# A change to a kernel

A Trainium2 kernel in raw Bass. Each change is traced through the code before it is run; then its result is given, and at the end why.

## The inputs

The reference program's inputs, by name, type and shape:

~~~text
L0_attn_hidden_states: float32 [8, 512, 256]
L0_attn_Wq: float32 [256, 384]
L0_attn_Wk: float32 [256, 384]
L0_attn_Wv: float32 [256, 384]
L0_attn_Wa: float32 [256, 6]
L0_attn_Wb: float32 [256, 6]
L0_attn_Wg: float32 [256, 384]
L0_attn_Wo: float32 [384, 256]
L0_attn_conv_q: float32 [384, 4]
L0_attn_conv_k: float32 [384, 4]
L0_attn_conv_v: float32 [384, 4]
L0_attn_rms_w: float32 [64]
L0_ffn_centroids: float32 [16, 256]
L0_ffn_gate_bias: float32 [16]
L0_ffn_wg_s: float32 [256, 256]
L0_ffn_wu_s: float32 [256, 256]
L0_ffn_wd_s: float32 [256, 256]
L0_ffn_wg: float32 [16, 256, 128]
L0_ffn_wu: float32 [16, 256, 128]
L0_ffn_wd: float32 [16, 128, 256]
L1_attn_W_K: float32 [16, 128, 256]
L1_attn_W_Q: float32 [16, 128, 256]
L1_attn_W_V: float32 [16, 128, 256]
L1_attn_W_O: float32 [256, 2048]
L1_ffn_lut: float32 [16]
L1_ffn_gate_idx: int32 [688, 256]
L1_ffn_up_idx: int32 [688, 256]
L1_ffn_down_idx: int32 [256, 688]
~~~

## The kernel

This version passes the check below. Parts that the changes do not touch are left out, as marked.

~~~python
from contextlib import ExitStack
import math
import numpy as np
import concourse.bass as bass
from concourse import mybir
ALU = mybir.AluOpType
ACT = mybir.ActivationFunctionType
F32 = mybir.dt.float32
F32R = mybir.dt.float32r
BF16 = mybir.dt.bfloat16
I32 = mybir.dt.int32
AX_X = mybir.AxisListType.X
P = 128
NB, T, D = 8, 512, 256
NT = T // P
KD = D // P
HEADS0, PAIRS = 6, 32
HALF = HEADS0 * PAIRS // 2
TAPS = 4
EPS = 1e-5
NEXP, NSHARED = 16, 2
NE = NEXP + NSHARED
SHARED_RATIO = 0.1
NH, DH = 16, 128
NPAIR = NH // 2
QUADS = NH // 4 - 1
SCALE = 1.0 / math.sqrt(DH)
NEG = -1e10
INTER = 688
INTER_PAD = -(-INTER // P) * P
NM = INTER_PAD // P
LUTN = 16
FW = KD * INTER_PAD * 2 + NM * D
LC = FW // NB
TWO_PI = 2 * math.pi
ROUND = 1.5 * 2.0 ** 23
PI_HI = 6.28125
PI_LO = TWO_PI - PI_HI
PI_MAX = 3.1415925
RSQRT_SEED = float(0x5F3759DF)
START = 1
LUT_STEPS = 2
LN_LINKS = 14
L0_LINKS = 50
RC_LINKS = 19
def two_layer_program(nc, x_in, w0, wab, cw, invf, rmsw, wo0, cent, gbias, wexp, iota16, lutk, wpair, fidx, lut, out):
    ctx = ExitStack()
    with ctx:
        def sb(name, shape, dt=F32):
            return ctx.enter_context(nc.sbuf_tensor(name, shape, dt))
        def sem(name):
            return ctx.enter_context(nc.semaphore(name))
        x1 = nc.dram_tensor("x1_between_stages", [NB + 1, T, D], F32, kind="Internal").ap()
        bank = [ctx.enter_context(nc.psum_tensor(f"bank{i}", [P, 512], F32)) for i in range(8)]
# ... lines 55 to 68 left out
        def sb1(name, shape, dt=F32):
            return stage1.enter_context(nc.sbuf_tensor(name, shape, dt))
        hT = sb1("hT", [P, KD, T])
        headsum = sb1("headsum", [HALF, 3])
        w0s = sb1("w0s", [P, KD, 6, 2, HALF])
# ... lines 74 to 93 left out
        def split1(name, shape):
            return [sb1(f"{name}_{part}", shape, F32R) for part in ("high", "low")]
        hm2 = split1("hm2", [P, KD, T])
        wgu2 = [split1(f"wgu2{i}", [P, 2 * D]) for i in range(2)]
        wdn2 = [split1(f"wdn2{i}", [P, D]) for i in range(2)]
        act2 = [split1(f"act2{i}", [P, T]) for i in range(2)]
        wgu = [sb1(f"wgu{i}", [P, 2 * D]) for i in range(2)]
        wdn = [sb1(f"wdn{i}", [P, D]) for i in range(2)]
        aff = sb1("aff", [P, NT, NEXP])
        bia = sb1("bia", [P, NT, NEXP])
        r1 = sb1("r1", [P, NT, NEXP])
        r2 = sb1("r2", [P, NT, NEXP])
        m1 = sb1("m1", [P, NT])
        pick = sb1("pick", [P, NT, NEXP])
        mask = sb1("mask", [P, NT, NE])
        sg = [sb1(f"sg{i}", [P, T]) for i in range(2)]
        act = [sb1(f"act{i}", [P, T]) for i in range(2)]
        stage1.close()
        def split(name, shape):
            return [sb(f"{name}_{part}", shape, F32R) for part in ("high", "low")]
        fw2 = split("fw2", [P, FW])
        h2 = split("h2", [P, KD, T])
        f2 = split("f2", [P, KD, T])
        wraw = [sb(f"wraw{i}", [P, 6 * D]) for i in range(2)]
        wraw_o = [sb(f"wraw_o{i}", [P, 2, D]) for i in range(2)]
        wqk2 = [split(f"wqk{i}", [P, 2, KD, DH]) for i in range(2)]
        wv2 = [split(f"wv{i}", [P, KD, 2 * DH]) for i in range(2)]
        wo2 = [split(f"wo{i}", [P, D]) for i in range(2)]
        q2 = split("q2", [P, T])
        k2 = split("k2", [P, T])
        v2 = [split(f"v2{i}", [P, NT, 2, DH]) for i in range(2)]
        pr = sb("pr", [P, NT, T])
        p2 = split("p2", [P, 3, T])
        z2 = split("z2", [P, T])
        negmax = sb("negmax", [P, NT])
        rsum = sb("rsum", [P, NT])
        rinv = sb("rinv", [P, NT])
        fsg = [sb(f"fsg{i}", [P, T]) for i in range(2)]
        ft = [sb(f"ft{i}", [P, T]) for i in range(2)]
        fa2 = split("fa2", [P, NM, T])
        def ffn_weights(part):
            w = fw2[part]
            return (w[:, 0:KD * INTER_PAD].rearrange("p (k n) -> p k n", k=KD),
                    w[:, KD * INTER_PAD:2 * KD * INTER_PAD].rearrange("p (k n) -> p k n", k=KD),
                    w[:, 2 * KD * INTER_PAD:].rearrange("p (m n) -> p m n", m=NM))
        s_const = sem("consts_loaded")
        s_made = sem("consts_made")
        s_made2 = sem("consts_selected")
        s_setup = sem("setup_by_vector")
        s_set = sem("setup_chain")
        s_pad = sem("extra_batch_stored")
        s_x0 = sem("x_loaded_stage1")
        s_x0free = sem("x_taken_stage1")
        s_x1 = sem("x_loaded_stage2")
        s_x1free = sem("x_taken_stage2")
        s_st1 = sem("x1_stored")
        s_st2 = sem("out_stored")
        s_kept1 = sem("residual_stored_stage1")
        s_xn = [sem(f"ln{n}_normalised") for n in range(4)]
        s_hTp = [sem(f"ln{n}_transposed") for n in range(4)]
        s_hTa = [sem(f"ln{n}_copied_by_scalar") for n in range(4)]
        s_hTv = [sem(f"ln{n}_copied_by_vector") for n in range(4)]
        s_lnc = [sem(f"ln{n}_chain") for n in range(4)]
        s_xdone = [sem(f"sublayer{n}_added") for n in range(4)]
        s_pv = sem("l0_projected_for_vector")
        s_pa = sem("l0_projected_for_scalar")
        s_cv = sem("l0_conv_done")
        s_ga = sem("l0_gates_read")
        s_gate = sem("l0_alpha_beta_tanh")
        s_ab = sem("l0_alpha_beta")
        s_rng = sem("l0_angle_reduced")
        s_abs = sem("l0_angle_abs")
        s_trig = sem("l0_sin_cos")
        s_scan = sem("l0_scanned")
        s_sq = sem("l0_squares")
        s_ms = sem("l0_square_sums")
        s_re = sem("l0_rms_spread")
        s_rT = sem("l0_rms_transposed")
        s_y = sem("l0_gated")
        s_o0 = sem("l0_out_product")
        s_l0 = sem("l0_chain")
        s_lg = sem("router_logits")
        s_lgc = sem("router_logits_clamped")
        s_ex = sem("router_exp")
        s_mask = sem("router_mask")
        s_rc = sem("router_chain")
        s_w = [sem(f"expert_gate_up_weights{i}") for i in range(2)]
        s_wd = [sem(f"expert_down_weights{i}") for i in range(2)]
        s_wgh = sem("expert_gate_up_weights_high")
        s_wgl = sem("expert_gate_up_weights_split")
        s_wdh = sem("expert_down_weights_high")
        s_wdl = sem("expert_down_weights_split")
        s_mh = sem("moe_input_high")
        s_ml = sem("moe_input_split")
        s_ah = sem("expert_activation_high")
        s_al = sem("expert_activation_split")
        s_gu = sem("expert_gate_product")
        s_up = sem("expert_up_product")
        s_silu = sem("expert_silu")
        s_act = sem("expert_activation")
        s_dn = sem("expert_down_product")
        s_acc = sem("expert_added")
        s_facc = sem("ffn_weights_moved")
        s_fidx = sem("ffn_indices_loaded")
        s_lut = sem("lut_chain")
        s_wr = [sem(f"head_weights_loaded{i}") for i in range(2)]
        s_wro = [sem(f"out_weights_loaded{i}") for i in range(2)]
        s_wrv = [sem(f"v_weights_loaded{i}") for i in range(2)]
        s_wqh = sem("head_qk_weights_high")
        s_wvh = sem("pair_v_weights_high")
        s_wv = sem("pair_v_weights_split")
        s_woh = sem("head_out_weights_high")
        s_wq = sem("head_qk_weights_split")
        s_wo = sem("head_out_weights_split")
        s_q = sem("q_product")
# ... lines 209 to 237 left out
        CONST_DMAS = 11
        block = ctx.enter_context(nc.Block())
        def rows(ap):
            return ap.rearrange("(n p) d -> p n d", p=P)
        SCORE_BANKS = ((0, 2), (1,), (3,))
        PROB_TILES = ((0,), (1, 3), (2,))
        PROB_COLS = (4 * P, 4 * P, 2 * P)
        def score(i):
            if i == 0:
                return bank[2][:, 3 * P:4 * P]
            return bank[{2: 2, 1: 3, 3: 4}[i]][:, 0:(i + 1) * P]
        def prob_at(j):
            return ((0, 0), (1, 0), (2, 0), (1, 3 * P))[j]
        @block.sync
        def _(sp):
            for dst, src in ((w0s, w0), (wabs, wab), (cws, cw), (invfs, invf), (rmsws, rmsw), (wo0s, wo0),
                             (cents, cent), (gbiass, gbias), (iotas, iota16), (lutks, lutk), (luts, lut)):
                sp.dma_start(dst[:], src).then_inc(s_const, 16)
            sp.dma_start(x1[NB, :, :], x_in[0, :, :]).then_inc(s_pad, 16)
            def load_experts(b, i):
                for p in range(2):
                    w = wexp[bass.ds(2 * i + p, 1), :, :].rearrange("a p n -> (a p) n")
                    gate_up_w, down_w = w[:, 0:2 * D], w[:, 2 * D:]
                    sp.wait_ge(s_wgl, b * NE + 2 * i + (p - 1 + 2 * START))
                    sp.dma_start(wgu[p][:], gate_up_w).then_inc(s_w[p], 16)
                    sp.wait_ge(s_wdl, b * NE + 2 * i + (p - 1 + 2 * START))
                    sp.dma_start(wdn[p][:], down_w).then_inc(s_wd[p], 16)
            sp.dma_start(xin[:], rows(x_in[0, :, :])).then_inc(s_x0, 16)
            with sp.Fori(0, NB) as b:
                indices = fidx[bass.ds(b, 1), :, :].rearrange("a p n -> (a p) n")
                sp.wait_ge(s_lut, LUT_STEPS * LUTN * b + START)
                sp.dma_start(fidxs[:], indices).then_inc(s_fidx, 16)
                load_experts(b, 0)
                next_x = rows(x_in[bass.ds(b + 1, 1), :, :].rearrange("a t d -> (a t) d"))
                sp.wait_ge(s_x0free, b + 1)
                sp.dma_start(xin[:], next_x).then_inc(s_x0, 16)
                with sp.Fori(1, NE // 2) as i:
                    load_experts(b, i)
            sp.wait_ge(s_st1, 16 * NB)
            sp.wait_ge(s_pad, 16)
            def pair_weights(p, w):
                return ((s_wr[p], wraw[p][:, 0:4 * D], w[:, 0:4 * D]),
                        (s_wrv[p], wraw[p][:, 4 * D:6 * D], w[:, 4 * D:6 * D]),
                        (s_wro[p], wraw_o[p][:].rearrange("p h d -> p (h d)"), w[:, 6 * D:]))
            def reload_pair(n, p, w):
                qk, v_, o = pair_weights(p, w)
                sp.wait_ge(s_wq, 2 * n - 2)
                sp.dma_start(qk[1], qk[2]).then_inc(qk[0], 16)
                sp.wait_ge(s_wv, n - 1)
                sp.dma_start(v_[1], v_[2]).then_inc(v_[0], 16)
                sp.wait_ge(s_wo, 2 * n - 2)
                sp.dma_start(o[1], o[2]).then_inc(o[0], 16)
            sp.dma_start(xin[:], rows(x1[0, :, :])).then_inc(s_x1, 16)
            for p in range(2):
                for loaded, dst, src in pair_weights(p, wpair[p]):
                    sp.dma_start(dst, src).then_inc(loaded, 16)
            with sp.Fori(0, NB) as b:
                next_x = rows(x1[bass.ds(b + 1, 1), :, :].rearrange("a t d -> (a t) d"))
                sp.wait_ge(s_x1free, b + 1)
                sp.dma_start(xin[:], next_x).then_inc(s_x1, 16)
                with sp.Fori(1, NPAIR // 2) as i:
                    for p in range(2):
                        reload_pair(b * NPAIR + 2 * i + p, p,
                                    wpair[bass.ds(2 * i + p, 1), :, :].rearrange("a p n -> (a p) n"))
                for p in range(2):
                    reload_pair(b * NPAIR + (NPAIR + p), p, wpair[p])
            for p in range(2):
                for loaded in (s_wr, s_wrv, s_wro):
                    sp.wait_ge(loaded[p], 16 * (NB * NPAIR // 2 + 1))
        @block.gpsimd
        def _(pool):
# ... lines 309 to 328 left out
            with pool.Fori(0, NB) as b:
                def low_gate_up(e, p):
                    pool.wait_ge(s_wgh, b * NE + e + 1)
                    pool.tensor_tensor(wgu2[p][1][:], wgu[p][:], wgu2[p][0][:].bitcast(F32), ALU.subtract
                                       ).then_inc(s_wgl, 1)
                def low_down(e, p):
                    pool.wait_ge(s_wdh, b * NE + e + 1)
                    pool.tensor_tensor(wdn2[p][1][:], wdn[p][:], wdn2[p][0][:].bitcast(F32), ALU.subtract
                                       ).then_inc(s_wdl, 1)
# ... lines 338 to 341 left out
                for e in range(LUTN):
# ... lines 343 to 347 left out
                    if e == 0:
                        pool.tensor_scalar(facc[:], fidxs[:], lutks[:, e:e + 1], luts[:, e:e + 1], ALU.is_equal,
                                           ALU.mult).then_inc(s_lut, LUT_STEPS)
                    else:
                        pool.tensor_scalar(ftmp[:], fidxs[:], lutks[:, e:e + 1], luts[:, e:e + 1], ALU.is_equal,
                                           ALU.mult).then_inc(s_lut, 1)
                        pool.wait_ge(s_lut, n + 1)
                        pool.tensor_tensor(facc[:], facc[:], ftmp[:], ALU.add).then_inc(s_lut, 1)
                for k in range(KD):
                    pool.wait_ge(s_mh, b * KD + k + 1)
                    pool.tensor_tensor(hm2[1][:, k, :], hT[:, k, :], hm2[0][:, k, :].bitcast(F32), ALU.subtract
                                       ).then_inc(s_ml, 1)
                low_down(1, 1)
                low_gate_up(2, 0)
                with pool.Fori(0, NE // 2 - 2) as i:
                    for c in range(2):
                        low_gate_up(2 * i + (c + 3), (c + 1) % 2)
                        low_down(2 * i + (c + 2), c)
                low_gate_up(NE - 1, 1)
                low_down(NE - 2, 0)
                low_down(NE - 1, 1)
                pool.wait_ge(s_acc, (b + 1) * NE + START)
                pool.dma_start(rows(x1[bass.ds(b, 1), :, :].rearrange("a t d -> (a t) d")), xr[:]).then_inc(s_st1, 16)
                pool.wait_ge(s_st1, b * 16 + 16)
                pool.sem_inc(s_kept1, 1)
            def low_qk_weights(g, e, r):
                high, low = (w[:].rearrange("p c k n -> p (c k n)") for w in wqk2[e])
                pool.wait_ge(s_wqh, g + 1)
                pool.tensor_tensor(low, wraw[r][:, 2 * e * D:2 * (e + 1) * D], high.bitcast(F32), ALU.subtract
                                   ).then_inc(s_wq, 1)
            def low_v_weights(n, r):
                high, low = (w[:].rearrange("p k n -> p (k n)") for w in wv2[r])
                pool.wait_ge(s_wvh, n + 1)
                pool.tensor_tensor(low, wraw[r][:, 4 * D:6 * D], high.bitcast(F32), ALU.subtract).then_inc(s_wv, 1)
            def low_out_weights(g, e, r):
                pool.wait_ge(s_woh, g + 1)
                pool.tensor_tensor(wo2[e][1][:], wraw_o[r][:, e, :], wo2[e][0][:].bitcast(F32), ALU.subtract
                                   ).then_inc(s_wo, 1)
            low_qk_weights(0, 0, 0)
            low_qk_weights(1, 1, 0)
            low_v_weights(0, 0)
            low_v_weights(1, 1)
            low_out_weights(0, 0, 0)
            with pool.Fori(0, NB * NH // 4) as i:
                for j in range(4):
                    low_out_weights(4 * i + (j + 1), (j + 1) % 2, (j + 1) // 2 % 2)
                    low_qk_weights(4 * i + (j + 2), j % 2, (j + 2) // 2 % 2)
                    if j % 2:
                        low_v_weights(2 * i + (j // 2 + 2), j // 2 % 2)
        @block.scalar
        def _(sc):
            sc.sem_inc(s_st2, 16)
            sc.wait_ge(s_made2, 5)
            def high(dst, src, done, scale=1.0):
                sc.activation(dst, src, ACT.Copy, scale=scale).then_inc(done, 1)
            def layer_norm_copy(n, b):
                sc.wait_ge(s_hTp[n], b + 1)
                sc.activation(hT[:, 0, :], bank[0][:], ACT.Copy).then_inc(s_hTa[n], 1)
            with sc.Fori(0, NB) as b:
                def high_gate_up(e, p, nload):
                    sc.wait_ge(s_w[p], nload * 16)
                    sc.wait_ge(s_up, b * NE + e - 1 + 2 * START)
                    high(wgu2[p][0][:], wgu[p][:], s_wgh)
                def high_down(e, p, nload):
                    sc.wait_ge(s_wd[p], nload * 16)
                    sc.wait_ge(s_dn, b * NE + e - 1 + 2 * START)
                    high(wdn2[p][0][:], wdn[p][:], s_wdh)
                def nload(i, c):
                    return b * (NE // 2) + (i + (c // 2 + 1))
                layer_norm_copy(0, b)
                high_gate_up(0, 0, nload(0, 0))
                high_gate_up(1, 1, nload(0, 1))
                high_down(0, 0, nload(0, 0))
                for hf in range(2):
                    for j, dst in enumerate((al, be, ge, go)):
                        sc.wait_ge(s_pa, b * 8 + hf * 4 + j + 1)
                        if j < 2:
                            sc.activation(dst[:, hf, :], bank[4 + j][0:HALF, :], ACT.Tanh, scale=0.5).then_inc(s_ga, 1)
                        else:
                            sc.activation(dst[:, hf, :], bank[4 + j][0:HALF, :], ACT.Silu).then_inc(s_ga, 1)
                    for j, dst in enumerate((al, be)):
                        sc.wait_ge(s_ga, b * 8 + hf * 4 + j + 1)
                        sc.activation(dst[:, hf, :], dst[:, hf, :], ACT.Copy, scale=0.5, bias=0.5
                                      ).then_inc(s_ab, 1)
                    sc.wait_ge(s_rng, b * 2 + hf + 1)
                    sc.activation(ab[:, hf, :], ang[:, hf, :], ACT.Abs).then_inc(s_abs, 1)
                    sc.activation(sn[:, hf, :], ang[:, hf, :], ACT.Sin)
                    sc.wait_ge(s_abs, b * 2 + hf + 1)
                    sc.activation(cs[:, hf, :], ab[:, hf, :], ACT.Sin, scale=-1.0, bias=half_pi[0:HALF, :]
                                  ).then_inc(s_trig, 1)
                for hf in range(2):
                    sc.wait_ge(s_scan, b * 2 + hf + 1)
                    sc.activation(sn[:, hf, :], oe[:, hf, :], ACT.Square)
                    sc.activation(cs[:, hf, :], oo[:, hf, :], ACT.Square).then_inc(s_sq, 1)
                layer_norm_copy(1, b)
                for k, copied in enumerate((s_hTa[1], s_hTv[1])):
                    sc.wait_ge(copied, b + 1)
                    high(hm2[0][:, k, :], hT[:, k, :], s_mh)
                sc.wait_ge(s_lgc, b + 1)
                sc.activation(aff[:], bia[:], ACT.Exp, scale=-1.0).then_inc(s_ex, 1)
                def silu_expert(e, p):
                    sc.wait_ge(s_gu, b * NE + e + 1)
                    sc.wait_ge(s_act, b * NE + e - 1 + 2 * START)
                    sc.activation(sg[p][:], bank[p][:], ACT.Silu).then_inc(s_silu, 1)
                def high_act(e, p):
                    sc.wait_ge(s_act, b * NE + e + 1 + 2 * START)
                    sc.wait_ge(s_dn, b * NE + e - 1 + 2 * START)
                    high(act2[p][0][:], act[p][:], s_ah)
# ... lines 456 to 474 left out
            def layer_norm_high(n, b, dst, bank0):
                sc.wait_ge(s_hTp[n], b + 1)
                for k in range(KD):
                    high(dst[0][:, k, :], bank[bank0 + k][:], s_hTa[n])
            def high_qk(g):
                sc.wait_ge(s_q, g + 1)
                high(q2[0][:], bank[0][:], s_qh, SCALE)
                sc.wait_ge(s_k, g + 1 + 2 * START)
                high(k2[0][:], bank[1][:], s_kh)
            def high_v(c, r, half, src):
                sc.wait_ge(s_v, c + 1 + 3 * START)
                high(v2[r][0][:, 2 * half:2 * half + 2].rearrange("p t h n -> p (t h n)"), src, s_vh)
            def high_qk_weights(g, e, r, nload):
                sc.wait_ge(s_wr[r], nload * 16)
                sc.wait_ge(s_k, g - 1 + 2 * START)
                high(wqk2[e][0][:].rearrange("p c k n -> p (c k n)"), wraw[r][:, 2 * e * D:2 * (e + 1) * D], s_wqh)
            def high_v_weights(n, r, nload):
                sc.wait_ge(s_wrv[r], nload * 16)
                sc.wait_ge(s_v, 2 * n - 2 + 3 * START)
                high(wv2[r][0][:].rearrange("p k n -> p (k n)"), wraw[r][:, 4 * D:6 * D], s_wvh)
            def high_out_weights(g, e, r, nload):
                sc.wait_ge(s_wro[r], nload * 16)
                sc.wait_ge(s_o, 2 * g - 2 + 3 * START)
                high(wo2[e][0][:], wraw_o[r][:, e, :], s_woh)
            def open_batch(b):
                layer_norm_high(2, b, h2, 0)
                high_qk(b * NH)
                high_v(b * NH, 0, 0, bank[5][:])
                high_v(b * NH + 1, 0, 1, bank[2][:])
# ... lines 504 to 513 left out
                def softmax(g):
                    for n, tiles in enumerate(SCORE_BANKS):
                        sc.wait_ge(s_mx, 3 * g + n + 1)
                        for i in tiles:
                            ins = sc.activation(pr[:, i, 0:(i + 1) * P], score(i), ACT.Exp, bias=negmax[:, i:i + 1],
                                                accum_out=rsum[:, i:i + 1])
                    ins.then_inc(s_e, 1)
                def high_probs(g):
                    for n in range(3):
                        sc.wait_ge(s_t, 3 * g + n + 1)
                        high(p2[0][:, n, 0:PROB_COLS[n]], bank[2 + n][:, 0:PROB_COLS[n]], s_ph)
                def high_z(g):
                    sc.wait_ge(s_z, g + 1)
                    high(z2[0][:], bank[0][:], s_zh)
                def head(i, j, last_pair=False, last=False):
                    g = b * NH + (4 * i + j)
                    def nload(pairs_on):
                        return b * (NPAIR // 2) + (i + (pairs_on // 2 + 1))
                    softmax(g)
                    if not last:
                        high_qk(g + 1)
                    on = (j + 1) // 2
                    high_out_weights(g + 1, (j + 1) % 2, on % 2, nload(on))
                    high_probs(g)
                    if not last_pair:
                        high_v(g + 2, (j // 2 + 1) % 2, j % 2, bank[5][:])
                    on = (j + 2) // 2
                    high_qk_weights(g + 2, j % 2, on % 2, nload(on))
                    if j % 2:
                        on = j // 2 + 2
                        high_v_weights(b * NPAIR + (2 * i + on), on % 2, nload(on))
                    high_z(g)
                with sc.Fori(0, QUADS) as i:
                    for j in range(4):
                        head(i, j)
                for j in range(4):
                    head(QUADS, j, last_pair=j >= 2, last=j == 3)
                open_batch(b + 1)
                layer_norm_high(3, b, f2, 3)
                def silu(m):
                    sc.wait_ge(s_fg, b * NM + m + 1)
                    if m >= 2:
                        sc.wait_ge(s_fm, b * NM + m - 1)
                    sc.activation(fsg[m % 2][:], bank[m % 2][:], ACT.Silu).then_inc(s_fs, 1)
                silu(0)
                for m in range(NM):
                    if m + 1 < NM:
                        silu(m + 1)
                    sc.wait_ge(s_fm, b * NM + m + 1)
                    high(fa2[0][:, m, :], ft[m % 2][:], s_fh)
                sc.wait_ge(s_xdone[3], b + 1 + START)
                sc.dma_start(rows(out[bass.ds(b, 1), :, :].rearrange("a t d -> (a t) d")), xr[:]).then_inc(s_st2, 16)
            sc.wait_ge(s_st2, 16 * NB + 16)
        @block.vector
        def _(ve_):
            v = ve_
            for s, n in ((s_acc, 1), (s_ob, 1), (s_xdone[3], 1), (s_act, 2), (s_al, 2), (s_facc, 1)):
                v.sem_inc(s, n * START)
            v.wait_ge(s_const, 16 * CONST_DMAS)
            v.memset(mask[:], SHARED_RATIO).then_inc(s_setup, 1)
            for k in range(KD):
                for j in range(2):
                    v.tensor_copy(wabr[:, k, j].rearrange("p h (a c) -> p (h a) c", c=PAIRS),
                                  wabs[:, k, j, :].unsqueeze(2).to_broadcast([P, HEADS0, PAIRS]))
            v.tensor_scalar(cws[:, 0], cws[:, 0], invfs[:, 0:1], -1.0, ALU.mult, ALU.mult)
            v.tensor_scalar(cws[:, 1], cws[:, 1], invfs[:, 0:1], None, ALU.mult).then_inc(s_setup, 1)
            v.wait_ge(s_setup, 2)
            def rsqrt(n, link, extra):
                link(v.tensor_scalar(ry[:, 0:n].bitcast(I32), va[:, 0:n].bitcast(I32), -0.5, RSQRT_SEED,
                                     ALU.mult, ALU.add))
                for _ in range(3):
                    link(v.tensor_tensor(rt[:, 0:n], ry[:, 0:n], ry[:, 0:n], ALU.mult))
                    link(v.scalar_tensor_tensor(rt[:, 0:n], rt[:, 0:n], -0.5, va[:, 0:n], ALU.mult, ALU.mult))
                    link(v.scalar_tensor_tensor(ry[:, 0:n], rt[:, 0:n], 1.5, ry[:, 0:n], ALU.add, ALU.mult))
            def layer_norm(n, b, src):
                done = [0]
                def link(ins):
                    done[0] += 1
                    ins.then_inc(s_lnc[n], 1)
                    v.wait_ge(s_lnc[n], b * LN_LINKS + done[0])
                for i in range(NT):
                    ins = v.bn_stats(stats[:, i, :], src[:, i, :])
                link(ins)
                v.tensor_tensor(mv[:, :, 0], stats[:, :, 1], stats[:, :, 4], ALU.add)
                v.tensor_tensor(rt[:, 0:NT], stats[:, :, 1], stats[:, :, 4], ALU.subtract)
                link(v.tensor_tensor(mv[:, :, 1], stats[:, :, 2], stats[:, :, 5], ALU.add))
                v.tensor_scalar(mv[:, :, 0], mv[:, :, 0], 0.5, None, ALU.mult)
                v.tensor_scalar(mv[:, :, 1], mv[:, :, 1], 1.0 / D, EPS, ALU.mult, ALU.add)
                link(v.tensor_tensor(rt[:, 0:NT], rt[:, 0:NT], rt[:, 0:NT], ALU.mult))
                link(v.scalar_tensor_tensor(va[:, 0:NT], rt[:, 0:NT], 0.25, mv[:, :, 1], ALU.mult, ALU.add))
                rsqrt(NT, link, 0)
                assert done[0] == LN_LINKS
                if n == 3:
                    v.wait_ge(s_hTp[2], b + 2)
                for i in range(NT):
                    ins = v.tensor_scalar(xn[:, i, :], src[:, i, :], mv[:, i, 0:1], ry[:, i:i + 1],
                                          ALU.subtract, ALU.mult)
                ins.then_inc(s_xn[n], 1)
            def layer_norm_copied(n, b):
                v.wait_ge(s_hTp[n], b + 1)
                v.tensor_copy(hT[:, 1, :], bank[1][:]).then_inc(s_hTv[n], 1)
            def layer_norm_low(n, b, dst, bank0):
                for k in range(KD):
                    v.wait_ge(s_hTa[n], b * KD + k + 1)
                    low(dst, bank[bank0 + k][:], s_hTv[n], lambda part: part[:, k, :])
            def low(parts, src, done, at=lambda part: part[:], scale=None):
                high_ = at(parts[0]).bitcast(F32)
                if scale is None:
                    v.tensor_tensor(at(parts[1]), src, high_, ALU.subtract).then_inc(done, 1)
                else:
                    v.scalar_tensor_tensor(at(parts[1]), src, scale, high_, ALU.mult, ALU.subtract).then_inc(done, 1)
            v.wait_ge(s_x0, 16)
            layer_norm(0, 0, xin)
            with v.Fori(0, NB) as b:
                layer_norm_copied(0, b)
                done = [0]
                def link(ins):
                    done[0] += 1
                    ins.then_inc(s_l0, 1)
                    v.wait_ge(s_l0, b * L0_LINKS + done[0])
                def conv_tile(n, dst, hf, quant, first):
                    v.wait_ge(s_pv, b * 8 + n + 1)
                    src = bank[n % 4][0:HALF, :]
                    tap = [cws[:, quant, hf, j:j + 1] for j in range(TAPS)]
                    d = dst[:, hf, :]
                    if first:
                        link(v.tensor_scalar(d, src, tap[TAPS - 1], None, ALU.mult))
                    else:
                        link(v.scalar_tensor_tensor(d, src, tap[TAPS - 1], d, ALU.mult, ALU.add))
                    for s in range(1, TAPS):
                        ins = v.scalar_tensor_tensor(d[:, s:T], src[:, 0:T - s], tap[TAPS - 1 - s], d[:, s:T],
                                                     ALU.mult, ALU.add)
                        if s < TAPS - 1:
                            link(ins)
                    ins.then_inc(s_cv, 1)
                    v.wait_ge(s_cv, b * 8 + n + 1)
                for hf in range(2):
                    conv_tile(4 * hf + 0, ang, hf, 0, True)
                    conv_tile(4 * hf + 1, ang, hf, 1, False)
                    a, n_ = ang[:, hf, :], turns[:, hf, :]
                    link(v.tensor_scalar(n_, a, 1.0 / TWO_PI, ROUND, ALU.mult, ALU.add))
                    link(v.tensor_scalar(n_, n_, ROUND, None, ALU.subtract))
                    link(v.scalar_tensor_tensor(a, n_, -PI_HI, a, ALU.mult, ALU.add))
                    link(v.scalar_tensor_tensor(a, n_, -PI_LO, a, ALU.mult, ALU.add))
                    v.tensor_scalar(a, a, PI_MAX, -PI_MAX, ALU.min, ALU.max).then_inc(s_rng, 1)
                    conv_tile(4 * hf + 2, ve, hf, 2, True)
                    conv_tile(4 * hf + 3, vo, hf, 3, True)
                for hf in range(2):
                    v.wait_ge(s_trig, b * 2 + hf + 1)
                    v.wait_ge(s_ab, b * 4 + 2 * hf + 2)
                    h = (slice(None), hf, slice(None))
                    v.tensor_tensor(cs[h], cs[h], be[h], ALU.mult)
                    link(v.tensor_tensor(sn[h], sn[h], be[h], ALU.mult))
                    v.tensor_tensor(t1[h], ve[h], cs[h], ALU.mult)
                    v.tensor_tensor(t2[h], vo[h], sn[h], ALU.mult)
                    v.tensor_tensor(t3[h], vo[h], cs[h], ALU.mult)
                    link(v.tensor_tensor(t4[h], ve[h], sn[h], ALU.mult))
                    v.tensor_tensor(t1[h], t1[h], t2[h], ALU.subtract)
                    link(v.tensor_tensor(t3[h], t3[h], t4[h], ALU.add))
                    v.tensor_tensor_scan(oe[h], al[h], t1[h], 0.0, ALU.mult, ALU.add)
                    v.tensor_tensor_scan(oo[h], al[h], t3[h], 0.0, ALU.mult, ALU.add).then_inc(s_scan, 1)
                v.wait_ge(s_scan, b * 2 + 2)
                v.wait_ge(s_ga, b * 8 + 8)
                for hf in range(2):
                    h = (slice(None), hf, slice(None))
                    v.scalar_tensor_tensor(ge[h], ge[h], rmsws[:, 0:1], oe[h], ALU.mult, ALU.mult)
                    ins = v.scalar_tensor_tensor(go[h], go[h], rmsws[:, 1:2], oo[h], ALU.mult, ALU.mult)
                link(ins)
                v.wait_ge(s_ms, b + 1)
                link(v.tensor_scalar(va[:], bank[2][:, 0:NT * HEADS0], 1.0 / (2 * PAIRS), EPS, ALU.mult, ALU.add))
                rsqrt(NT * HEADS0, link, 0)
                v.tensor_copy(rexp[:].rearrange("p t h c -> p (t h) c"),
                              ry[:].unsqueeze(2).to_broadcast([P, NT * HEADS0, PAIRS])).then_inc(s_re, 1)
                v.wait_ge(s_rT, b + 1)
                for hf in range(2):
                    h = (slice(None), hf, slice(None))
                    v.tensor_tensor(ge[h], ge[h], bank[4 + hf][0:HALF, :], ALU.mult)
                    ins = v.tensor_tensor(go[h], go[h], bank[4 + hf][0:HALF, :], ALU.mult)
                ins.then_inc(s_y, 1)
                assert done[0] == L0_LINKS, done[0]
                v.wait_ge(s_o0, b + 1)
                v.wait_ge(s_kept1, b + START)
                for i in range(2):
                    ins = v.tensor_tensor(xr[:, 2 * i:2 * i + 2, :].rearrange("p n d -> p (n d)"), bank[6 + i][:],
                                          xin[:, 2 * i:2 * i + 2, :].rearrange("p n d -> p (n d)"), ALU.add)
                ins.then_inc(s_x0free, 1)
                v.wait_ge(s_x0free, b + 1)
                layer_norm(1, b, xr)
                layer_norm_copied(1, b)
                rdone = [0]
                def rlink(ins):
                    rdone[0] += 1
                    ins.then_inc(s_rc, 1)
                    v.wait_ge(s_rc, b * RC_LINKS + rdone[0])
                v.wait_ge(s_lg, b + 1)
                v.tensor_scalar(bia[:], bank[2][:, 0:NT * NEXP].rearrange("p (t e) -> p t e", t=NT), -87.0, None,
                                ALU.max).then_inc(s_lgc, 1)
                v.wait_ge(s_ex, b + 1)
                rlink(v.tensor_scalar(r1[:], aff[:], 1.0, None, ALU.add))
                rlink(v.reciprocal(aff[:], r1[:]))
                rlink(v.tensor_tensor(bia[:], aff[:], gbiass[:], ALU.add))
                for turn in range(2):
                    rlink(v.tensor_reduce(m1[:], bia[:], AX_X, ALU.max))
                    rlink(v.tensor_tensor(r1[:], bia[:], m1[:].unsqueeze(2).to_broadcast([P, NT, NEXP]), ALU.is_lt))
                    rlink(v.scalar_tensor_tensor(r1[:].rearrange("p t e -> p (t e)"),
                                                 r1[:].rearrange("p t e -> p (t e)"), float(NE),
                                                 iotas[:].rearrange("p t e -> p (t e)"), ALU.mult, ALU.add))
                    rlink(v.tensor_reduce(m1[:], r1[:], AX_X, ALU.min))
                    dst = pick if turn == 0 else r2
                    rlink(v.tensor_tensor(dst[:], iotas[:], m1[:].unsqueeze(2).to_broadcast([P, NT, NEXP]),
                                          ALU.is_equal))
                    if turn == 0:
                        rlink(v.scalar_tensor_tensor(bia[:].rearrange("p t e -> p (t e)"),
                                                     pick[:].rearrange("p t e -> p (t e)"), -3.0e38,
                                                     bia[:].rearrange("p t e -> p (t e)"), ALU.mult, ALU.add))
                rlink(v.tensor_tensor(pick[:], pick[:], r2[:], ALU.add))
                rlink(v.tensor_tensor(pick[:], pick[:], aff[:], ALU.mult))
                rlink(v.tensor_reduce(m1[:], pick[:], AX_X, ALU.add))
                rlink(v.tensor_scalar(m1[:], m1[:], 1e-9, None, ALU.add))
                rlink(v.reciprocal(m1[:], m1[:]))
                assert rdone[0] == RC_LINKS, rdone[0]
                v.tensor_tensor(mask[:, :, 0:NEXP], pick[:], m1[:].unsqueeze(2).to_broadcast([P, NT, NEXP]),
                                ALU.mult).then_inc(s_mask, 1)
                v.wait_ge(s_mask, b + 1)
                def activate(g, p):
                    v.wait_ge(s_silu, g + 1)
                    v.wait_ge(s_up, g + 1 + 2 * START)
                    v.wait_ge(s_al, g - 1 + 2 * START)
                    v.tensor_tensor(act[p][:], sg[p][:], bank[2 + p][:], ALU.mult).then_inc(s_act, 1)
                    v.wait_ge(s_ah, g + 1)
                    low(act2[p], act[p][:], s_al)
                def accumulate(g, e, p):
                    v.wait_ge(s_dn, g + 1 + 2 * START)
                    v.wait_ge(s_acc, g + START)
                    for i in range(NT):
                        ins = v.scalar_tensor_tensor(xr[:, i, :], bank[4 + 2 * p + i // 2][:, (i % 2) * D:(i % 2 + 1) * D],
                                                     mask[:, i, bass.ds(e, 1)], xr[:, i, :], ALU.mult, ALU.add)
                    ins.then_inc(s_acc, 1)
                activate(b * NE, 0)
                with v.Fori(0, NE - 2, 2) as e:
# ... lines 754 to 764 left out
            def low_qk(g):
                v.wait_ge(s_qh, g + 1)
                low(q2, bank[0][:], s_ql, scale=SCALE)
                v.wait_ge(s_kh, g + 1)
                low(k2, bank[1][:], s_kl)
            def low_v(c, r, half, src):
                v.wait_ge(s_vh, c + 1)
                low(v2[r], src, s_vl, lambda part: part[:, 2 * half:2 * half + 2].rearrange("p t h n -> p (t h n)"))
            def open_batch(b):
                low_qk(b * NH)
                low_v(b * NH, 0, 0, bank[5][:])
                low_v(b * NH + 1, 0, 1, bank[2][:])
# ... lines 777 to 785 left out
                def score_max(g):
                    for n, tiles in enumerate(SCORE_BANKS):
                        v.wait_ge(s_s, 3 * g + n + 1)
                        for i in tiles:
                            ins = v.tensor_reduce(negmax[:, i:i + 1], score(i), AX_X, ALU.max, negate=True)
                        ins.then_inc(s_mx, 1)
                def low_probs(g):
                    for n in range(3):
                        v.wait_ge(s_ph, 3 * g + n + 1)
                        low(p2, bank[2 + n][:, 0:PROB_COLS[n]], s_pl, lambda part: part[:, n, 0:PROB_COLS[n]])
                def low_z(g):
                    v.wait_ge(s_zh, g + 1)
                    low(z2, bank[0][:], s_zl)
                def invert_sums(g):
                    v.wait_ge(s_ob, g + START)
                    v.reciprocal(rinv[:], rsum[:]).then_inc(s_ri, 1)
                def add_out(g):
                    v.wait_ge(s_ri, g + 1)
                    v.wait_ge(s_x1free, b + 1)
                    v.wait_ge(s_ob, g + START)
                    for n in range(2):
                        v.wait_ge(s_o, 2 * g + n + 1 + 3 * START)
                        for i in (2 * n, 2 * n + 1):
                            ins = v.scalar_tensor_tensor(xr[:, i, :], bank[6 + n][:, (i % 2) * D:(i % 2 + 1) * D],
                                                         rinv[:, i:i + 1], xr[:, i, :], ALU.mult, ALU.add)
                    ins.then_inc(s_ob, 1)
# ... lines 812 to 834 left out
                add_out(b * NH + NH - 1)
                layer_norm_low(2, b + 1, h2, 0)
                v.wait_ge(s_ob, b * NH + NH + START)
                layer_norm(3, b, xr)
                open_batch(b + 1)
                layer_norm_low(3, b, f2, 3)
                def ffn_product(m):
                    v.wait_ge(s_fs, b * NM + m + 1)
                    v.wait_ge(s_fu, b * NM + m + 1)
                    if m >= 2:
                        v.wait_ge(s_fa, b * NM + m - 1)
                    v.tensor_tensor(ft[m % 2][:], fsg[m % 2][:], bank[2 + m % 2][:], ALU.mult).then_inc(s_fm, 1)
                def ffn_low(m):
                    v.wait_ge(s_fh, b * NM + m + 1)
                    low(fa2, ft[m % 2][:], s_fa, lambda part: part[:, m, :])
                ffn_product(0)
                for m in range(NM):
                    if m + 1 < NM:
                        ffn_product(m + 1)
                    ffn_low(m)
                v.wait_ge(s_fd, b + 1)
                for i in range(2):
                    x2 = xr[:, 2 * i:2 * i + 2, :].rearrange("p n d -> p (n d)")
                    ins = v.tensor_tensor(x2, bank[6 + i][:], x2, ALU.add)
                ins.then_inc(s_xdone[3], 1)
        @block.tensor
        def _(pe):
            mm = pe.matmul
            for s, n in ((s_dn, 2), (s_up, 2), (s_o, 3), (s_v, 3), (s_k, 2)):
                pe.sem_inc(s, n * START)
            pe.wait_ge(s_const, 16 * CONST_DMAS)
            pe.wait_ge(s_made2, 5)
            pe.wait_ge(s_setup, 2)
            def mm3(dst, w, x, start, stop):
                mm(dst, w[0], x[0], start=start, stop=False)
                mm(dst, w[0], x[1], start=False, stop=False)
                return mm(dst, w[1], x[0], start=False, stop=stop)
            def parts(pair, at):
                return [at(t) for t in pair]
            def layer_norm_transpose(n, b, bank0=0):
                pe.wait_ge(s_xn[n], b + 1)
                for k in range(KD):
                    for i in range(NT):
                        ins = pe.transpose(bank[bank0 + k][:, i * P:(i + 1) * P], xn[:, i, k * P:(k + 1) * P],
                                           ident[:])
                ins.then_inc(s_hTp[n], 1)
                pe.wait_ge(s_hTa[n], (b + 1) * (1 if n < 2 else KD))
                pe.wait_ge(s_hTv[n], (b + 1) * (1 if n < 2 else KD))
            def project3(dst, w_at, x):
                for k in range(KD):
                    ins = mm3(dst, [w_at(part, k) for part in range(2)], parts(x, lambda t: t[:, k, :]),
                              k == 0, k == KD - 1)
                return ins
            def project(dst, w):
                for k in range(KD):
                    ins = mm(dst, w(k), hT[:, k, :], start=(k == 0), stop=(k == KD - 1))
                return ins
            with pe.Fori(0, NB) as b:
                layer_norm_transpose(0, b)
                for hf in range(2):
                    def w_of(q):
                        return lambda k: w0s[:, k, q, hf, :]
                    def ab_of(j):
                        return lambda k: wabr[:, k, j, hf, :]
                    plan = [("v", 0, w_of(0)), ("v", 1, w_of(1)), ("a", 0, ab_of(0)), ("a", 1, ab_of(1)),
                            ("v", 2, w_of(2)), ("v", 3, w_of(3)), ("a", 2, w_of(4)), ("a", 3, w_of(5))]
                    for kind, j, w in plan:
                        if hf == 1:
                            pe.wait_ge(s_cv if kind == "v" else s_ga, b * 8 + j + 1)
                        dst = bank[j if kind == "v" else 4 + j][0:HALF, :]
                        project(dst, w).then_inc(s_pv if kind == "v" else s_pa, 1)
                pe.wait_ge(s_cv, b * 8 + 8)
                for hf in range(2):
                    pe.wait_ge(s_sq, b * 2 + hf + 1)
                    for i in range(NT):
                        dst = bank[2][:, i * HEADS0 + 3 * hf:i * HEADS0 + 3 * hf + 3]
                        mm(dst, sn[:, hf, i * P:(i + 1) * P], headsum[:], start=True, stop=False)
                        ins = mm(dst, cs[:, hf, i * P:(i + 1) * P], headsum[:], start=False, stop=True)
                ins.then_inc(s_ms, 1)
                pe.wait_ge(s_re, b + 1)
                pe.wait_ge(s_ga, b * 8 + 8)
                for hf in range(2):
                    for i in range(NT):
                        ins = pe.transpose(bank[4 + hf][0:HALF, i * P:(i + 1) * P],
                                           rexp[:, i, 3 * hf:3 * hf + 3, :].rearrange("p h c -> p (h c)"), ident[:])
                ins.then_inc(s_rT, 1)
                pe.wait_ge(s_y, b + 1)
                for i in range(NT):
                    dst = bank[6 + i // 2][:, (i % 2) * D:(i % 2 + 1) * D]
                    n = 0
                    for hf in range(2):
                        for par, src in enumerate((ge, go)):
                            ins = mm(dst, src[:, hf, i * P:(i + 1) * P], wo0s[:, hf, par, :], start=(n == 0),
                                     stop=(n == 3))
                            n += 1
                ins.then_inc(s_o0, 1)
                layer_norm_transpose(1, b)
                for i in range(NT):
                    for k in range(KD):
                        ins = mm(bank[2][:, i * NEXP:(i + 1) * NEXP], hT[:, k, i * P:(i + 1) * P], cents[:, k, :],
                                 start=(k == 0), stop=(k == KD - 1))
                ins.then_inc(s_lg, 1)
                def gate_up(g, p, first=False):
                    pe.wait_ge(s_wgl, g + 1 + 2 * START)
                    if first:
                        pe.wait_ge(s_lgc, b + 1)
                        pe.wait_ge(s_ml, b * KD + KD)
                    else:
                        pe.wait_ge(s_silu, g - 1)
                    project3(bank[p][:], lambda part, k: wgu2[p][part][:, k * P:(k + 1) * P], hm2).then_inc(s_gu, 1)
                    if not first:
                        pe.wait_ge(s_act, g - 1 + 2 * START)
                    project3(bank[2 + p][:], lambda part, k: wgu2[p][part][:, D + k * P:D + (k + 1) * P], hm2
                             ).then_inc(s_up, 1)
                def down(g, p):
                    pe.wait_ge(s_wdl, g + 1 + 2 * START)
                    pe.wait_ge(s_al, g + 1 + 2 * START)
                    for i in range(NT):
                        ins = mm3(bank[4 + 2 * p + i // 2][:, (i % 2) * D:(i % 2 + 1) * D],
                                  parts(act2[p], lambda t: t[:, i * P:(i + 1) * P]), parts(wdn2[p], lambda t: t[:]),
                                  True, True)
                    ins.then_inc(s_dn, 1)
# ... lines 957 to 959 left out
                with pe.Fori(0, NE // 2 - 1) as i:
                    for p in (1, 0):
                        g = b * NE + 2 * i + (2 - p)
                        gate_up(g + 1, 1 - p)
                        pe.wait_ge(s_acc, g - 1 + START)
                        down(g, p)
                pe.wait_ge(s_acc, b * NE + NE - 2 + START)
                down(b * NE + NE - 1, 1)
            def make_qk(g, e):
                pe.wait_ge(s_wq, g + 1)
                project3(bank[0][:], lambda part, k: wqk2[e][part][:, 0, k, :], h2).then_inc(s_q, 1)
                project3(bank[1][:], lambda part, k: wqk2[e][part][:, 1, k, :], h2).then_inc(s_k, 1)
            def make_v(n, r, half, dst):
                pe.wait_ge(s_wv, n + 1)
                for i in range(2):
                    for k in range(KD):
                        at = (2 * half + i) * P
                        ins = mm3(dst[:, 2 * i * DH:2 * (i + 1) * DH], parts(h2, lambda t: t[:, k, at:at + P]),
                                  parts(wv2[r], lambda t: t[:, k, :]), k == 0, k == KD - 1)
                ins.then_inc(s_v, 1)
            def open_batch(b):
                layer_norm_transpose(2, b)
                make_qk(b * NH, 0)
                pe.wait_ge(s_vl, b * NH)
                make_v(b * NPAIR, 0, 0, bank[5])
                make_v(b * NPAIR, 0, 1, bank[2])
# ... lines 986 to 991 left out
                def scores(g):
                    pe.wait_ge(s_ql, g + 1)
                    pe.wait_ge(s_kl, g + 1)
                    for tiles in SCORE_BANKS:
                        for i in tiles:
                            dst = score(i)
                            mm3(dst, parts(q2, lambda t: t[:, i * P:(i + 1) * P]),
                                parts(k2, lambda t: t[:, 0:(i + 1) * P]), True, False)
                            ins = mm(dst[:, i * P:(i + 1) * P], ident_bf[:], causal[:], start=False, stop=True)
                        ins.then_inc(s_s, 1)
                def transpose_probs(g):
                    pe.wait_ge(s_e, g + 1)
                    for tiles in PROB_TILES:
                        for j in tiles:
                            n, c = prob_at(j)
                            for i in range(j, NT):
                                at = c + (i - j) * P
                                ins = pe.transpose(bank[2 + n][:, at:at + P], pr[:, i, j * P:(j + 1) * P], ident[:])
                        ins.then_inc(s_t, 1)
# ... lines 1011 to 1021 left out
                def project_out(g, e):
                    pe.wait_ge(s_wo, g + 1)
                    pe.wait_ge(s_zl, g + 1)
                    pe.wait_ge(s_ob, g + START)
                    for n in range(2):
                        for i in (2 * n, 2 * n + 1):
                            ins = mm3(bank[6 + n][:, (i % 2) * D:(i % 2 + 1) * D],
                                      parts(z2, lambda t: t[:, i * P:(i + 1) * P]), parts(wo2[e], lambda t: t[:]),
                                      True, True)
                        ins.then_inc(s_o, 1)
# ... lines 1032 to 1080 left out
_OUT = (NB, T, D)
def kernel(**inputs):
# ... lines 1083 to 1085 left out
    def halves(w, parity):
        return w[..., parity::2].reshape(*w.shape[:-1], 2, HALF)
    def kt(w):
        return w.reshape(KD, P, -1).transpose(1, 0, 2)
# ... lines 1090 to 1096 left out
    invf = np.tile((1.0 / 10000.0 ** (np.arange(0, 64, 2, dtype=np.float32) / np.float32(64))).astype(np.float32), 3)
    rw = np.tile(a["L0_attn_rms_w"].reshape(PAIRS, 2), (3, 1))
    wo0 = a["L0_attn_Wo"].reshape(2, HALF, 2, D).transpose(1, 0, 2, 3)
    cent = kt(a["L0_ffn_centroids"].T)
    gb = np.tile(a["L0_ffn_gate_bias"], (P, NT, 1))
# ... lines 1102 to 1104 left out
    def ekt(w):
        return w.reshape(NE, KD, P, P).transpose(0, 2, 1, 3).reshape(NE, P, D)
    wexp = np.concatenate([ekt(gate), ekt(up), down], 2)
    iota = np.tile(np.arange(NEXP, dtype=np.float32), (P, NT, 1))
    lutk = np.tile(np.arange(NE, dtype=np.float32), (P, 1))
# ... lines 1110 to 1115 left out
    def padded(idx):
        return np.concatenate([idx, np.full((INTER_PAD - INTER, D), LUTN, idx.dtype)])
# ... lines 1118 to 1127 left out
    for name, arr in named.items():
        arr = np.ascontiguousarray(arr)
        arrays[f"in_{name}"] = arr
        args.append(nc.dram_tensor(f"in_{name}", arr.shape, mybir.dt.from_np(arr.dtype), kind="ExternalInput").ap())
    args.append(nc.dram_tensor("out_x", _OUT, F32, kind="ExternalOutput").ap())
# ... lines 1133 to 1136 left out
~~~

## The check

Each version is built for the chip and then run in the instruction-level simulator with its race detector on. The run must end, and the outputs must be finite and agree with the reference within bounds. A version can fail by a data race, a semaphore race, a deadlock, NaN or inf, wrong values, a read of memory that it has not written, or a refusal by the build. The simulator fills memory that was never written with NaN and refuses most reads of bytes that still belong to an earlier tile.

## Change 1, to the kernel above

~~~diff
--- before.py
+++ after.py
@@ -140,7 +140,6 @@
         s_made = sem("consts_made")
         s_made2 = sem("consts_selected")
         s_setup = sem("setup_by_vector")
-        s_set = sem("setup_chain")
         s_pad = sem("extra_batch_stored")
         s_x0 = sem("x_loaded_stage1")
         s_x0free = sem("x_taken_stage1")
@@ -159,7 +158,6 @@
         s_pa = sem("l0_projected_for_scalar")
         s_cv = sem("l0_conv_done")
         s_ga = sem("l0_gates_read")
-        s_gate = sem("l0_alpha_beta_tanh")
         s_ab = sem("l0_alpha_beta")
         s_rng = sem("l0_angle_reduced")
         s_abs = sem("l0_angle_abs")
@@ -402,7 +400,8 @@
                 sc.activation(dst, src, ACT.Copy, scale=scale).then_inc(done, 1)
             def layer_norm_copy(n, b):
                 sc.wait_ge(s_hTp[n], b + 1)
-                sc.activation(hT[:, 0, :], bank[0][:], ACT.Copy).then_inc(s_hTa[n], 1)
+                for k in range(KD if n == 0 else 1):
+                    sc.activation(hT[:, k, :], bank[k][:], ACT.Copy).then_inc(s_hTa[n], 1)
             with sc.Fori(0, NB) as b:
                 def high_gate_up(e, p, nload):
                     sc.wait_ge(s_w[p], nload * 16)
@@ -565,8 +564,7 @@
                 sc.dma_start(rows(out[bass.ds(b, 1), :, :].rearrange("a t d -> (a t) d")), xr[:]).then_inc(s_st2, 16)
             sc.wait_ge(s_st2, 16 * NB + 16)
         @block.vector
-        def _(ve_):
-            v = ve_
+        def _(v):
             for s, n in ((s_acc, 1), (s_ob, 1), (s_xdone[3], 1), (s_act, 2), (s_al, 2), (s_facc, 1)):
                 v.sem_inc(s, n * START)
             v.wait_ge(s_const, 16 * CONST_DMAS)
@@ -609,9 +607,9 @@
                     ins = v.tensor_scalar(xn[:, i, :], src[:, i, :], mv[:, i, 0:1], ry[:, i:i + 1],
                                           ALU.subtract, ALU.mult)
                 ins.then_inc(s_xn[n], 1)
-            def layer_norm_copied(n, b):
-                v.wait_ge(s_hTp[n], b + 1)
-                v.tensor_copy(hT[:, 1, :], bank[1][:]).then_inc(s_hTv[n], 1)
+            def layer_norm_copy(b):
+                v.wait_ge(s_hTp[1], b + 1)
+                v.tensor_copy(hT[:, 1, :], bank[1][:]).then_inc(s_hTv[1], 1)
             def layer_norm_low(n, b, dst, bank0):
                 for k in range(KD):
                     v.wait_ge(s_hTa[n], b * KD + k + 1)
@@ -625,7 +623,6 @@
             v.wait_ge(s_x0, 16)
             layer_norm(0, 0, xin)
             with v.Fori(0, NB) as b:
-                layer_norm_copied(0, b)
                 done = [0]
                 def link(ins):
                     done[0] += 1
@@ -699,7 +696,7 @@
                 ins.then_inc(s_x0free, 1)
                 v.wait_ge(s_x0free, b + 1)
                 layer_norm(1, b, xr)
-                layer_norm_copied(1, b)
+                layer_norm_copy(b)
                 rdone = [0]
                 def rlink(ins):
                     rdone[0] += 1
@@ -878,8 +875,9 @@
                         ins = pe.transpose(bank[bank0 + k][:, i * P:(i + 1) * P], xn[:, i, k * P:(k + 1) * P],
                                            ident[:])
                 ins.then_inc(s_hTp[n], 1)
-                pe.wait_ge(s_hTa[n], (b + 1) * (1 if n < 2 else KD))
-                pe.wait_ge(s_hTv[n], (b + 1) * (1 if n < 2 else KD))
+                pe.wait_ge(s_hTa[n], (b + 1) * (1 if n == 1 else KD))
+                if n > 0:
+                    pe.wait_ge(s_hTv[n], (b + 1) * (1 if n == 1 else KD))
             def project3(dst, w_at, x):
                 for k in range(KD):
                     ins = mm3(dst, [w_at(part, k) for part in range(2)], parts(x, lambda t: t[:, k, :]),
@@ -901,6 +899,8 @@
                     for kind, j, w in plan:
                         if hf == 1:
                             pe.wait_ge(s_cv if kind == "v" else s_ga, b * 8 + j + 1)
+                        elif (kind, j) == ("a", 0):
+                            pe.wait_ge(s_acc, b * NE + START)
                         dst = bank[j if kind == "v" else 4 + j][0:HALF, :]
                         project(dst, w).then_inc(s_pv if kind == "v" else s_pa, 1)
                 pe.wait_ge(s_cv, b * 8 + 8)
~~~

### Trace

1. Hunks in order.
   - Semaphores `s_set` and `s_gate` are dropped.
   - Scalar's `layer_norm_copy` loops over `k in range(KD if n == 0 else 1)`: hT[:, 0] and hT[:, 1], banks 0 and 1, and `s_hTa[0]` rises by 2 a batch.
   - The vector block takes `v` as its parameter.
   - The vector helper becomes `layer_norm_copy(b)`, for layer norm 1 only.
   - The vector call for n=0 goes, with its wait on `s_hTp[0]` and its increment of `s_hTv[0]`; the later call is renamed.
   - PE's `layer_norm_transpose` waits on `s_hTa[n]` for (b+1)·1 if n is 1, else (b+1)·2, and on `s_hTv[n]` only for n>0.
   - In `plan`, at hf=0 before ("a", 0), PE waits `s_acc >= b*NE + START`.

2. Names. Printed code has no use of `s_set` or `s_gate`: both tanh activations increment `s_ga`. Lines 309 to 328 and other left-out ranges might use them, which cannot be seen. The parameter `v` replaces `v = ve_`, and buffer `ve` is separate. Both printed calls of `layer_norm_copied` are handled: one removed, one renamed.

3. Counts on `s_hTa[0]`. KD = 256/128 = 2. At b=0 scalar adds 2 and PE waits for 2; at b=3 the total is 8 and PE waits for 8; at b=7 both are 16. For n=1, scalar adds 1 and vector adds 1, and PE waits b+1 on each. For n=2 and 3, scalar's `layer_norm_high` and vector's `layer_norm_low` add 2 each, and PE waits for 2(b+1). `s_hTv[0]` is neither incremented nor waited on in the printed lines.

4. Is the new scalar access legal? `bank[1][:]` is [128, 512] F32 in PSUM, and hT[:, 1, :] is [128, 512] F32 in SBUF. ScalarE reads PSUM and writes SBUF, as the Trainium skill's PSUM page allows. The operand is of the same form as the k=0 copy.

5. Could PE write bank 1 while scalar still copies it? The next writer is `project` for ("v", 1), after `pe.wait_ge(s_hTa[0], 2(b+1))`. The second increment rides on the bank 1 activation itself, so both reads have completed. ScalarE is strict FIFO, and the value 2(b+1) needs both increments in any case. That also covers the read of hT[:, 1] by the matmuls.

6. Could scalar overwrite hT[:, 1] while batch b-1 still reads it? The last readers are the PE router product, scalar's own `high(hm2[0]...)`, and pool's subtraction ending in `s_ml`. Scalar first waits `s_hTp[0] >= b+1`. That increment follows PE's first `gate_up` of b-1, which waited `s_ml >= (b-1)*KD + KD`, so pool has finished. The router matmuls precede the transposes on PE, where the TensorE page says matmuls complete in program order. Vector's earlier write of hT[:, 1] was awaited through `s_hTv[1]` by PE and by scalar. WAW and WAR are both ordered.

7. The opposite direction: vector writes hT[:, 1] for layer norm 1 of batch b after `s_hTp[1] >= b+1`. PE reached those transposes after awaiting `s_hTa[0]` and issuing all projections from hT. Ordered.

8. What did the dropped `s_hTv[0]` wait also cover on PE? Vector incremented it only after finishing batch b-1, so it protected banks that vector read last. Those reads are `activate` on banks 2 and 3, and `accumulate` on banks 4 to 7.
   - Banks 2 and 3: `down` of every expert waits `s_al >= g+1+2`, and `s_al` comes after `act` was produced from bank 2+p. The last, g = b·18-1, is therefore covered before PE leaves the batch.
   - Banks 0 and 1: silu reads them before that same `s_al`.
   - Banks 4 and 5 (expert 16, p=0) and 6 and 7 (expert 17, p=1): before the last `down`, PE awaits only `s_acc` at NE-2+START of the batch, so accumulates 16 and 17 may still be running when the next batch begins. This is the real exposure.

9. Does the added wait close it? The order at hf=0 is v0 (bank 0), v1 (bank 1), then a0 (bank 4). Nothing touches banks 4 to 7 before a0. The transposes for n=0 use banks 0 and 1. `s_acc` starts at START=1 and gains 1 per accumulate, so after batch 0 it is 19. At b=1 the wait is 18+1 = 19, which needs all 18. At b=4 it is 73, and at b=7 it is 127. At b=0 it is 1, met by vector's opening `sem_inc`. Exact on every trip.

10. Could that wait deadlock? Accumulates 16 and 17 of b-1 need `s_dn` from downs already issued on PE. They need nothing from PE's batch b if vector places them before its next trip; lines 754 to 764 are left out. The vector batch b-1 body must hold all 18 for pool's `s_acc >= (b+1)*NE + START` and the next trip to hold. PE waits at a0 having already issued v0 and v1. No cycle appears. Only vector increments `s_acc`, and it cannot run ahead of PE, so no semaphore race arises.

11. What did vector lose with its `s_hTp[0]` wait? Its next action is `v.wait_ge(s_pv, b*8 + n + 1)`. That increment is later on PE than the transposes and than the scalar wait, so it carries more. The overwrite of xn in `layer_norm(1, ...)` comes after `s_o0`, so the transposes have read xn. The scratch `stats`, `mv` and `ry` is reused only after that `s_pv` wait, whose increment follows PE's wait on `s_xn[0]`, and conv writes `ang`, unrelated to the layer-norm results.

12. Did scalar rely on vector through PE and the old wait? Scalar rewrites al, be, ge and go after `s_pa`. Vector's reads of al and be in b-1 precede `s_scan`, which scalar awaited. Its uses of ge and go precede `s_y`, awaited by PE before its own matmul reads, and those precede `s_pa`. `aff` is rewritten after `s_lgc`, a vector increment of the current batch. Each has its own path.

13. Weighing. The riskiest access is PE's write of bank 4 at ("a", 0), against vector's accumulates of the previous batch. It is closed by `pe.wait_ge(s_acc, b * NE + START)`. The scalar copy into hT[:, 1] is closed by `s_hTp[0]` and the doubled `s_hTa[0]` wait. What remains is unseen use of a dropped name. The forecast is that the version passes with unchanged values.

Verdict before the run: it passes the check (chance of passing: 94 in 100).

### Result

The version passed the check.

## Why change 1 passed

A near version failed with a data race:

~~~text
PsumBankConflict: PSUM bank conflict (core 0): PE WRITE(bank4) and the earlier DVE READ(bank4) both use PSUM bank 4, partitions 0-31, and nothing orders them: the earlier instruction is DVE instruction #290 and engine PE is only synchronized with DVE instructions through #288.
[cut]
~~~

From that version to this one:

~~~diff
--- before.py
+++ after.py
@@ -141,5 +141,4 @@
         s_made2 = sem("consts_selected")
         s_setup = sem("setup_by_vector")
-        s_set = sem("setup_chain")
         s_pad = sem("extra_batch_stored")
         s_x0 = sem("x_loaded_stage1")
@@ -160,5 +159,4 @@
         s_cv = sem("l0_conv_done")
         s_ga = sem("l0_gates_read")
-        s_gate = sem("l0_alpha_beta_tanh")
         s_ab = sem("l0_alpha_beta")
         s_rng = sem("l0_angle_reduced")
@@ -567,6 +565,5 @@
             sc.wait_ge(s_st2, 16 * NB + 16)
         @block.vector
-        def _(ve_):
-            v = ve_
+        def _(v):
             for s, n in ((s_acc, 1), (s_ob, 1), (s_xdone[3], 1), (s_act, 2), (s_al, 2), (s_facc, 1)):
                 v.sem_inc(s, n * START)
@@ -903,4 +900,6 @@
                         if hf == 1:
                             pe.wait_ge(s_cv if kind == "v" else s_ga, b * 8 + j + 1)
+                        elif (kind, j) == ("a", 0):
+                            pe.wait_ge(s_acc, b * NE + START)
                         dst = bank[j if kind == "v" else 4 + j][0:HALF, :]
                         project(dst, w).then_inc(s_pv if kind == "v" else s_pa, 1)
~~~

The weak place is PE's hf=0 write of bank 4 in the next batch, against vector's last `accumulate` reads. Before the change, vector ran `layer_norm_copied(0, b)` after finishing the previous batch. PE waited on its `s_hTv[0]`, so that wait also covered banks 4 to 7. With that copy on scalar, `s_hTa[0]` says nothing about vector's last two accumulates. PE's last `s_acc` wait in a batch is `b * NE + NE - 2 + START`: the initial 1 plus 16 of the 18 accumulates. Experts 16 (banks 4, 5) and 17 (banks 6, 7) are left open.

The added `pe.wait_ge(s_acc, b * NE + START)` needs 19 at b=1, which is all 18 accumulates. It stands before ("a", 0), the first write of banks 4 to 7 in the batch.

The near version lacks that wait. Its message names a PE write of bank 4, an earlier DVE read #290, and ordering only through #288. That read is likely one of expert 16's accumulate reads. The other differing lines only drop semaphores without printed uses and rename the block parameter.

The rule comes from the PSUM page, which says two engines on one bank and quadrant at once raise an error, and from the message, which asks for an order between them.

On a chip. No chip run of this version is shown, and a pass in the simulator leaves that open.

The trace in hindsight. The forecast was right. Step 8 decided it: it asked what else the removed `s_hTv[0]` wait covered and found accumulates 16 and 17 open. Step 9 closed that with the exact values 1, 19, 73 and 127, which recount correctly. Step 10 rests in part on the left-out vector expert loop, and step 2 on unseen ranges that might use a dropped name. The pass settles both doubts for the build and the simulator: no missing name, no deadlock. The near run confirms step 8's exposure on bank 4; banks 5 to 7 without the wait are not run separately.

To carry over. When a copy moves from one engine to another and its semaphore wait goes with it, list every earlier access of the old engine that the wait also ordered, PSUM banks reused in the next loop trip included, and find the line that now orders each.
